# Rescheduling of the interleaved node-block work in the two edge passes: the `run_pass` turn order and the place of the vector engine's block in pass 1

A Trainium2 kernel in raw Bass, reviewed for correctness before it was run.

## The reference

~~~python
import numpy as np
import jax
import jax.numpy as jnp
def _softmax(x, axis=-1):
    return jax.nn.softmax(x, axis=axis)
def _gelu(x):
    return jax.nn.gelu(x, approximate=True)
def _silu(x):
    return jax.nn.silu(x)
def _sigmoid(x):
    return jax.nn.sigmoid(x)
def _layernorm(x, axis=-1, eps=1e-05):
    m = jnp.mean(x, axis=axis, keepdims=True)
    v = jnp.var(x, axis=axis, keepdims=True)
    return (x - m) / jnp.sqrt(v + eps)
def _scatter_add(tgt, idx, src, axis=0):
    return tgt.at[idx].add(src)
def _segment_sum(src, seg, n):
    return jax.ops.segment_sum(src, seg, n)
kernel_name = 'mk_gnn_resnorm_d2_gnn_r8_e47116'
def setup_inputs(seed: int=0):
    np.random.seed(seed)
    _w = jnp.asarray
    def _rec_inputs():
        import jax
        import jax.numpy as jnp
        _gk = jax.random.key(seed)
        x = -0.0001006 + 1 * jax.random.normal(jax.random.fold_in(_gk, 1), (6250, 96), jnp.float32)
        src = jax.random.randint(jax.random.fold_in(_gk, 2), (100000,), 0, 6250, jnp.int32)
        dst = jax.random.randint(jax.random.fold_in(_gk, 3), (100000,), 0, 6250, jnp.int32)
        _o = jnp.argsort(dst, stable=True)
        src = src[_o]
        dst = dst[_o]
        edge_attr_32 = 0.000196303 + 1.00016 * jax.random.normal(jax.random.fold_in(_gk, 11), (100000, 32), jnp.float32)
        edge_weight = jax.random.uniform(jax.random.fold_in(_gk, 13), (100000,), jnp.float32, 0.0, 1)
        return (x, src, dst, edge_attr_32, edge_weight)
    x, src, dst, edge_attr_32, edge_weight = _rec_inputs()
    def _L0_gnn_setup():
        import jax, jax.numpy as jnp
        import numpy as np
        N, E = (6250, 100000)
        ND, ED = (96, 32)
        def _gelu(x):
            return jax.nn.gelu(x, approximate=False)
        key = jax.random.key(seed)
        ks = jax.random.split(key, 16)
        s = lambda fan_in: 1.0 / np.sqrt(fan_in)
        inp = {'x': jax.random.normal(ks[0], (N, ND), jnp.float32), 'edge_index': jax.random.randint(ks[1], (2, E), 0, N, jnp.int32), 'edge_attr': jax.random.normal(ks[2], (E, ED), jnp.float32), 'mW1': jax.random.uniform(ks[3], (ND + ED, ND), jnp.float32, -s(ND + ED), s(ND + ED)), 'mb1': jnp.zeros((ND,), jnp.float32), 'mW2': jax.random.uniform(ks[4], (ND, ND), jnp.float32, -s(ND), s(ND)), 'mb2': jnp.zeros((ND,), jnp.float32), 'gW1': jax.random.uniform(ks[5], (ND + ED, ND), jnp.float32, -s(ND + ED), s(ND + ED)), 'gb1': jnp.zeros((ND,), jnp.float32), 'gW2': jax.random.uniform(ks[6], (ND, 1), jnp.float32, -s(ND), s(ND)), 'gb2': jnp.zeros((1,), jnp.float32), 'uW1': jax.random.uniform(ks[7], (2 * ND, ND), jnp.float32, -s(2 * ND), s(2 * ND)), 'ub1': jnp.zeros((ND,), jnp.float32), 'uW2': jax.random.uniform(ks[8], (ND, ND), jnp.float32, -s(ND), s(ND)), 'ub2': jnp.zeros((ND,), jnp.float32), 'ln_g': jnp.ones((ND,), jnp.float32), 'ln_b': jnp.zeros((ND,), jnp.float32)}
        return inp
    _L0_gnn_all = _L0_gnn_setup()
    _L0_gnn_in = {k: v for k, v in _L0_gnn_all.items() if k in ('mW1', 'mb1', 'mW2', 'mb2', 'gW1', 'gb1', 'gW2', 'gb2', 'uW1', 'ub1', 'uW2', 'ub2', 'ln_g', 'ln_b')}
    del _L0_gnn_all
    def _L1_gnn_setup():
        import jax, jax.numpy as jnp
        import numpy as np
        N_NODES = 6250
        N_EDGES = 100000
        D_IN = 96
        D_OUT = 96
        key = jax.random.key(seed)
        k1, k2, k3 = jax.random.split(key, 3)
        x = jax.random.normal(k1, (N_NODES, D_IN), dtype=jnp.float32)
        edge_index = jax.random.randint(k2, (2, N_EDGES), 0, N_NODES, dtype=jnp.int64)
        edge_weight = jnp.ones((N_EDGES,), dtype=jnp.float32)
        W = jax.random.normal(k3, (D_IN, D_OUT), dtype=jnp.float32) * (1.0 / np.sqrt(D_IN))
        b = jnp.zeros((D_OUT,), dtype=jnp.float32)
        return {'x': x, 'edge_index': edge_index, 'edge_weight': edge_weight, 'W': W, 'b': b}
    _L1_gnn_all = _L1_gnn_setup()
    _L1_gnn_in = {k: v for k, v in _L1_gnn_all.items() if k in ('W', 'b')}
    del _L1_gnn_all
    return {'x': x, 'src': src, 'dst': dst, 'edge_attr_32': edge_attr_32, 'edge_weight': edge_weight, 'L0_gnn_mW1': _L0_gnn_in['mW1'], 'L0_gnn_mb1': _L0_gnn_in['mb1'], 'L0_gnn_mW2': _L0_gnn_in['mW2'], 'L0_gnn_mb2': _L0_gnn_in['mb2'], 'L0_gnn_gW1': _L0_gnn_in['gW1'], 'L0_gnn_gb1': _L0_gnn_in['gb1'], 'L0_gnn_gW2': _L0_gnn_in['gW2'], 'L0_gnn_gb2': _L0_gnn_in['gb2'], 'L0_gnn_uW1': _L0_gnn_in['uW1'], 'L0_gnn_ub1': _L0_gnn_in['ub1'], 'L0_gnn_uW2': _L0_gnn_in['uW2'], 'L0_gnn_ub2': _L0_gnn_in['ub2'], 'L0_gnn_ln_g': _L0_gnn_in['ln_g'], 'L0_gnn_ln_b': _L0_gnn_in['ln_b'], 'L1_gnn_W': _L1_gnn_in['W'], 'L1_gnn_b': _L1_gnn_in['b']}
def reference(x, src, dst, edge_attr_32, edge_weight, L0_gnn_mW1, L0_gnn_mb1, L0_gnn_mW2, L0_gnn_mb2, L0_gnn_gW1, L0_gnn_gb1, L0_gnn_gW2, L0_gnn_gb2, L0_gnn_uW1, L0_gnn_ub1, L0_gnn_uW2, L0_gnn_ub2, L0_gnn_ln_g, L0_gnn_ln_b, L1_gnn_W, L1_gnn_b):
    import jax
    import jax.numpy as jnp
    def _L0_gnn_ref(x, edge_index, edge_attr, mW1, mb1, mW2, mb2, gW1, gb1, gW2, gb2, uW1, ub1, uW2, ub2, ln_g, ln_b):
        import jax, jax.numpy as jnp
        import numpy as np
        N, E = (6250, 100000)
        ND, ED = (96, 32)
        def _gelu(x):
            return jax.nn.gelu(x, approximate=False)
        src, dst = (edge_index[0], edge_index[1])
        edge_input = jnp.concatenate([x[src], edge_attr], axis=-1)
        messages = _gelu(edge_input @ mW1 + mb1) @ mW2 + mb2
        gates = jax.nn.sigmoid(_gelu(edge_input @ gW1 + gb1) @ gW2 + gb2)
        aggregated = jax.ops.segment_sum(messages * gates, dst, num_segments=x.shape[0])
        combined = jnp.concatenate([x, aggregated], axis=-1)
        update = _gelu(combined @ uW1 + ub1) @ uW2 + ub2
        h = x + update
        mu = jnp.mean(h, axis=-1, keepdims=True)
        var = jnp.mean(jnp.square(h - mu), axis=-1, keepdims=True)
        return (h - mu) * jax.lax.rsqrt(var + 1e-05) * ln_g + ln_b
    def _L1_gnn_ref(x, edge_index, edge_weight, W, b):
        import jax, jax.numpy as jnp
        import numpy as np
        N_NODES = 6250
        N_EDGES = 100000
        D_IN = 96
        D_OUT = 96
        N = x.shape[0]
        row, col = (edge_index[0], edge_index[1])
        loop = jnp.arange(N, dtype=edge_index.dtype)
        row = jnp.concatenate([row, loop])
        col = jnp.concatenate([col, loop])
        ew = jnp.concatenate([edge_weight, jnp.ones((N,), dtype=edge_weight.dtype)])
        deg = jax.ops.segment_sum(ew, col, num_segments=N)
        dinv = jnp.where(deg > 0, jax.lax.rsqrt(deg), 0.0)
        norm = dinv[row] * ew * dinv[col]
        h = x @ W
        msg = h[row] * norm[:, None]
        out = jax.ops.segment_sum(msg, col, num_segments=N)
        return out + b
    edge_index = jnp.stack([src, dst])
    x = _layernorm(x + _L0_gnn_ref(x, edge_index, edge_attr_32, L0_gnn_mW1, L0_gnn_mb1, L0_gnn_mW2, L0_gnn_mb2, L0_gnn_gW1, L0_gnn_gb1, L0_gnn_gW2, L0_gnn_gb2, L0_gnn_uW1, L0_gnn_ub1, L0_gnn_uW2, L0_gnn_ub2, L0_gnn_ln_g, L0_gnn_ln_b), axis=-1)
    x = _layernorm(x + _L1_gnn_ref(x, edge_index, edge_weight, L1_gnn_W, L1_gnn_b), axis=-1)
    return x
_drawn_inputs = setup_inputs
def setup_inputs(seed=0):
    import zlib
    import numpy as np
    out = dict(_drawn_inputs(seed))
    spreads = {'L0_gnn_mb1': (0.0, 0.428),
     'L0_gnn_mb2': (0.0, 0.1),
     'L0_gnn_gb1': (0.0, 2.0),
     'L0_gnn_ub1': (0.0, 0.314),
     'L0_gnn_ub2': (0.0, 0.1),
     'L0_gnn_ln_g': (1.0, 0.2),
     'L0_gnn_ln_b': (0.0, 0.1),
     'L1_gnn_b': (0.0, 0.1)}
    factors = {'edge_attr_32': 3.863, 'L0_gnn_gW1': 8.0, 'L0_gnn_gW2': 8.0}
    for name, (base, spread) in spreads.items():
        noise = np.random.default_rng([zlib.crc32(name.encode()), seed]).standard_normal(out[name].shape)
        drawn = base * np.exp(spread * noise) if base else spread * noise
        out[name] = jnp.asarray(drawn.astype(out[name].dtype))
    for name, factor in factors.items():
        out[name] = (out[name] * factor).astype(out[name].dtype)
    return out
~~~

## The kernel before

This version passed the check below.

~~~python
import concourse.bass as bass
from concourse import mybir
from contextlib import ExitStack
P = 128
N, E = 6250, 100000
ND, ED = 96, 32
TG = 8
GE = TG * P
TURNS = -(-E // (2 * GE))
NG = 2 * TURNS
NT = NG * TG
NB = -(-N // P)
NP = NB * P
W = 80
NW = -(-NP // W)
AW = NP + 2 * W
VC = ND + 2
HC = 2 * ND
SLOTS = 4
PAIRS = TURNS // 2
LAG = 2
SQUASH_AFTER = 1
EPS = 1e-5
ROOT_SEED = float(0x5F3759DF)
assert ND + ED == P and NB == TURNS == 2 * PAIRS + 1
def gnn_kernel(nc, t, out):
    fp32, i32, bf16 = mybir.dt.float32, mybir.dt.int32, mybir.dt.bfloat16
    ALU = mybir.AluOpType
    ACT = mybir.ActivationFunctionType
    AX = mybir.AxisListType.X
    ds = bass.ds
    x1s_table = nc.dram_tensor("x1s_table", [NP, ND], fp32, kind="Internal").ap()
    ctx = ExitStack()
    with ctx:
        def sb(name, shape, dt=fp32):
            return ctx.enter_context(nc.sbuf_tensor(name, shape, dt))
        def sem(name):
            return ctx.enter_context(nc.semaphore(name))
        ident = sb("ident", [P, P])
        before = sb("before", [P, NG])
        ones = sb("ones", [P, P])
        ones_b = sb("ones_b", [P, P], bf16)
        iota_w = sb("iota_w", [P, W])
        iota_i = sb("iota_i", [P, W], i32)
        win_i = sb("win_i", [P, NW], i32)
        win_off = sb("win_off", [P, NW])
        due_i = sb("due_i", [P, 1], i32)
        due = sb("due", [P, 1])
        pick_w = sb("pick_w", [P, 1])
        w1 = sb("w1", [P, HC])
        b1 = sb("b1", [3, 2, HC])
        b1_rest = sb("b1_rest", [3, 2, HC])
        b1_part = sb("b1_part", [3, 2, HC])
        b1_sum = sb("b1_sum", [3, 2, HC])
        b1_hi = sb("b1_hi", [3, 2, HC], bf16)
        b1_split = sb("b1_split", [P, 2, HC], bf16)
        gw2 = sb("gw2", [P, ND])
        gb2 = sb("gb2", [P, 1])
        half_gb2 = sb("half_gb2", [P, 1])
        mw2 = sb("mw2", [ND + 1, ND])
        uw1x = sb("uw1x", [ND + 1, ND])
        uw1a = sb("uw1a", [ND, ND])
        uw2 = sb("uw2", [ND + 1, ND])
        w_gcn = sb("w_gcn", [ND, ND])
        ln_g = sb("ln_g", [P, ND])
        ln_b = sb("ln_b", [P, ND])
        b_gcn = sb("b_gcn", [P, ND])
        dst_rows = sb("dst_rows", [NG, GE], i32)
        lo = sb("lo", [NG, 1])
        hi = sb("hi", [NG, 1])
        reach = sb("reach", [NG, 1])
        crossed = sb("crossed", [NG, NW])
        extra = sb("extra", [NG, 1])
        spread = sb("spread", [NG, 3 * NG + 1])
        lo_all = sb("lo_all", [P, NG])
        steer = sb("steer", [1, 3 * NG + 1], i32)
        dst_i = sb("dst_i", [P, NT], i32)
        dst_rel = sb("dst_rel", [P, NT])
        weight = sb("weight", [P, NT])
        x_t = sb("x_t", [ND + 1, NP])
        x_nat = sb("x_nat", [P, NB, ND])
        x1b = sb("x1b", [P, NB, ND])
        dinv = sb("dinv", [P, NB])
        acc1 = sb("acc1", [VC, AW])
        acc2 = sb("acc2", [ND, AW])
        idx = [sb(f"idx{v}", [P, TG], i32) for v in range(SLOTS)]
        rows = [sb(f"rows{v}", [P, TG, ND]) for v in range(SLOTS)]
        feat = [sb(f"feat{u}", [P, GE]) for u in range(2)]
        hid = [sb(f"hid{u}", [P, TG, HC]) for u in range(2)]
        vals = [sb(f"vals{u}", [P, TG, VC]) for u in range(2)]
        hot = [sb(f"hot{u}", [P, TG, W]) for u in range(2)]
        logit = [sb(f"logit{u}", [P, TG]) for u in range(2)]
        squash = [sb(f"squash{u}", [P, TG]) for u in range(2)]
        prod = sb("prod", [P, TG, ND])
        far_rel = sb("far_rel", [P, TG])
        far_hot = sb("far_hot", [P, TG, W])
        agg_t = sb("agg_t", [ND, P])
        upd_t = sb("upd_t", [ND + 1, P])
        wsum = sb("wsum", [P, P])
        h = sb("h", [P, ND])
        h_g = sb("h_g", [P, ND])
        h2 = sb("h2", [P, ND])
        h2_c = sb("h2_c", [P, ND])
        xs = sb("xs", [P, ND])
        y = sb("y", [P, ND])
        stats = sb("stats", [P, 2, 6])
        mv = sb("mv", [P, 2, 2])
        rin = sb("rin", [P, 3])
        root = sb("root", [P, 3])
        step = sb("step", [P, 3])
        deg = sb("deg", [P, 1])
        def psum(name):
            return ctx.enter_context(nc.psum_tensor(name, [P, 512], fp32))
        ps_xt = [psum(f"ps_xt{k}") for k in range(2)]
        ps_hid = [psum(f"ps_hid{k}") for k in range(2)]
        ps_win = [psum(f"ps_win{k}") for k in range(2)]
        ps_bt = psum("ps_bt")
        ps_bn = psum("ps_bn")
        s_win_in = sem("s_win_in")
        s_dst = sem("s_dst")
        s_w1 = sem("s_w1")
        s_wts = sem("s_wts")
        s_nodes = sem("s_nodes")
        s_const = sem("s_const")
        s_fill = sem("s_fill")
        s_chain = sem("s_chain")
        s_spread = sem("s_spread")
        s_bcast = sem("s_bcast")
        s_steer = sem("s_steer")
        s_bias = sem("s_bias")
        s_idx = [sem(f"s_idx{v}") for v in range(SLOTS)]
        s_edge = [sem(f"s_edge{u}") for u in range(2)]
        s_rows = [sem(f"s_rows{v}") for v in range(SLOTS)]
        s_xt = sem("s_xt")
        s_feat = sem("s_feat")
        s_pre = sem("s_pre")
        s_gelu = sem("s_gelu")
        s_logit = sem("s_logit")
        s_squash = sem("s_squash")
        s_vals = sem("s_vals")
        s_win = sem("s_win")
        s_acc = sem("s_acc")
        s_far_hot = sem("s_far_hot")
        s_far_win = sem("s_far_win")
        s_wsum = sem("s_wsum")
        s_agg = sem("s_agg")
        s_aggc = sem("s_aggc")
        s_upre = sem("s_upre")
        s_ugelu = sem("s_ugelu")
        s_upd = sem("s_upd")
        s_updr = sem("s_updr")
        s_xs = sem("s_xs")
        s_xst = sem("s_xst")
        s_xstc = sem("s_xstc")
        s_xsw = sem("s_xsw")
        s_idx2 = [sem(f"s_idx2{v}") for v in range(SLOTS)]
        s_rows2 = [sem(f"s_rows2{v}") for v in range(SLOTS)]
        s_hot2 = sem("s_hot2")
        s_win2 = [sem(f"s_win2{u}") for u in range(2)]
        s_acc2 = sem("s_acc2")
        s_far_hot2 = sem("s_far_hot2")
        s_far_win2 = sem("s_far_win2")
        s_sum2 = sem("s_sum2")
        s_fin = sem("s_fin")
        s_finr = sem("s_finr")
        s_y = sem("s_y")
        s_out = sem("s_out")
        def at(eng, place):
            return place if isinstance(place, int) else eng.snap(place)
        def wait(eng, s, count):
            if not isinstance(count, int) or count > 0:
                eng.wait_ge(s, count)
        def run_pass(eng, step_fn, block_a=None, block_b=None, lag_b=LAG + 1, close=None, finish=None):
            def second_part(b):
                if block_b is not None:
                    block_b(b)
            def turn(k, q, easy):
                i = 2 * k + q
                if not (isinstance(i, int) and i == 0):
                    step_fn(k, 2 * q, easy, None)
                if easy and not (isinstance(i, int) and i < lag_b):
                    second_part(i - lag_b)
                step_fn(k, 2 * q + 1, easy, None if not easy or (isinstance(i, int) and i < LAG) else i - LAG)
            step_fn(0, 0, True, None)
            eng.wait_ge(s_steer, 1)
            hard = eng.value_load(steer[0:1, 3 * NG:3 * NG + 1], min_val=0, max_val=NG * NW)
            with eng.If(hard < 1):
                for i in range(4):
                    turn(i // 2, i % 2, True)
                with eng.Fori(2, PAIRS) as k:
                    turn(k, 0, True)
                    turn(k, 1, True)
                turn(PAIRS, 0, True)
                if close is not None:
                    close(True)
                for b in range(TURNS - lag_b, NB - LAG - 1):
                    second_part(b)
                if block_a is not None:
                    for b in range(NB - LAG, NB):
                        block_a(b)
                        second_part(b - 1)
                    second_part(NB - 1)
                if finish is not None:
                    finish()
            with eng.Else():
                turn(0, 0, False)
                turn(0, 1, False)
                with eng.Fori(1, PAIRS) as k:
                    turn(k, 0, False)
                    turn(k, 1, False)
                turn(PAIRS, 0, False)
                if close is not None:
                    close(False)
                if block_a is not None:
                    block_a(0)
                    with eng.Fori(1, NB) as b:
                        block_a(b)
                        second_part(b - 1)
                    second_part(NB - 1)
                if finish is not None:
                    finish()
        def spaced(items):
            return items + [None] * (TG // 2 - len(items))
        src_view = t["src_t"].rearrange("p (g c) -> p g c", g=NG)
        edge_view = t["edge_t"].rearrange("f (g c) -> f g c", g=NG)
        x1s_view = x1s_table.rearrange("(b p) c -> p b c", p=P)
        out_view = out.rearrange("(b p) c -> p b c", p=P)
        def flat(ap):
            return ap.rearrange("p a b -> p (a b)")
        WTS = [(w1[:, 0:ND], t["mW1"]), (w1[:, ND:HC], t["gW1"]),
               (b1[:, 0, 0:ND], t["mb1_3"]), (b1[:, 0, ND:HC], t["gb1_3"]),
               (b1[:, 1, 0:ND], t["mb1_3"]), (b1[:, 1, ND:HC], t["gb1_3"]),
               (gw2[:, :], t["gW2"]), (gb2[:, :], t["gb2"]),
               (mw2[0:ND, :], t["mW2"]), (mw2[ND:ND + 1, :], t["mb2"]),
               (uw1x[0:ND, :], t["uW1"][0:ND, :]), (uw1x[ND:ND + 1, :], t["ub1"]),
               (uw1a[:, :], t["uW1"][ND:HC, :]),
               (uw2[0:ND, :], t["uW2"]), (uw2[ND:ND + 1, :], t["ub2"]),
               (w_gcn[:, :], t["W"]), (ln_g[:, :], t["ln_g"]), (ln_b[:, :], t["ln_b"]),
               (b_gcn[:, :], t["b"])]
        N_W1 = 6
        W1_LANDED, WTS_LANDED = 16 * N_W1, 16 * (len(WTS) - N_W1)
        block = ctx.enter_context(nc.Block())
        @block.sync
        def _(sp):
            def load_idx(g, v, sems):
                sp.dma_start(idx[v][:, :], src_view[:, ds(g, 1), :].rearrange("p o c -> p (o c)")).then_inc(sems[v], 16)
            def load1(k, v, easy, b):
                if isinstance(k, int) and k == 0:
                    return
                g = at(sp, SLOTS * k + v)
                sp.wait_ge(s_xt, 2 * g - 6)
                load_idx(g, v, s_idx)
            load_idx(0, 0, s_idx)
            load_idx(1, 1, s_idx)
            sp.dma_start(dst_rows[:, :], t["dst_rows"]).then_inc(s_win_in, 16)
            sp.dma_start(feat[0][ND:P, :], edge_view[:, 0, :]).then_inc(s_edge[0], 16)
            for dst, src in WTS[:N_W1]:
                sp.dma_start(dst, src).then_inc(s_w1, 16)
            load_idx(2, 2, s_idx)
            load_idx(3, 3, s_idx)
            sp.dma_start(dst_i[:, :], t["dst_t"]).then_inc(s_dst, 16)
            sp.dma_start(weight[:, :], t["weight_t"]).then_inc(s_dst, 16)
            for dst, src in WTS[N_W1:]:
                sp.dma_start(dst, src).then_inc(s_wts, 16)
            sp.dma_start(feat[1][ND:P, :], edge_view[:, 1, :]).then_inc(s_edge[1], 16)
            sp.dma_start(x_t[:, :], t["x_t"]).then_inc(s_nodes, 16)
            sp.dma_start(x_nat[:, :, :], t["x_nat"].rearrange("(b p) c -> p b c", p=P)).then_inc(s_nodes, 16)
            run_pass(sp, load1)
            def load2(k, v, easy, b):
                g = at(sp, SLOTS * k + v)
                if isinstance(k, int) and k == 0:
                    sp.wait_ge(s_xt, 2 * (NG - (NG - 1 - v) % SLOTS))
                else:
                    sp.wait_ge(s_win2[v % 2], 2 * k + v // 2 - 1)
                load_idx(g, v, s_idx2)
            run_pass(sp, load2)
        @block.gpsimd
        def _(pool):
            def gathers(landed, v, table, idx_sem, rows_sem, known):
                pool.wait_ge(*known)
                pool.wait_ge(idx_sem[v], landed)
                for k in range(TG):
                    nc.gpsimd.indirect_dma_start(
                        out=rows[v][:, k, :], out_offset=None, in_=table,
                        in_offset=bass.IndirectOffsetOnAxis(ap=idx[v][:, k:k + 1], axis=0)).then_inc(rows_sem[v], 16)
            def const(ins):
                ins.then_inc(s_const, 1)
                return 1
            n_const = 0
            gathers(16, 0, t["x_nat"], s_idx, s_rows, (s_idx[0], 16))
            n_const += const(nc.gpsimd.memset(ident[:, :], 0.0))
            n_const += const(nc.gpsimd.memset(ones[:, :], 1.0))
            n_const += const(nc.gpsimd.memset(ones_b[:, :], 1.0))
            n_const += const(nc.gpsimd.iota(iota_i[:, :], [[1, W]], base=0, channel_multiplier=0))
            n_const += const(nc.gpsimd.iota(win_i[:, :], [[W, NW]], base=0, channel_multiplier=0))
            n_const += const(nc.gpsimd.iota(due_i[:, :], [[0, 1]], base=-P * (LAG - 1), channel_multiplier=P // 2))
            pool.wait_ge(s_const, n_const)
            n_const += const(nc.gpsimd.affine_select(out=ident[:, :], in_=ident[:, :], compare_op=ALU.not_equal, fill=1.0,
                                                     base=0, pattern=[[-1, P]], channel_multiplier=1))
            n_const += const(nc.gpsimd.affine_select(out=before[:, :], in_=ones[:, 0:NG], compare_op=ALU.is_gt, fill=0.0,
                                                     base=0, pattern=[[1, NG]], channel_multiplier=-1))
            n_const += const(nc.gpsimd.affine_select(out=pick_w[:, :], in_=ones[:, 0:1], compare_op=ALU.is_gt, fill=0.0,
                                                     base=-ND, pattern=[[0, 1]], channel_multiplier=1))
            assert n_const == N_CONST
            for v in range(1, SLOTS):
                gathers(16, v, t["x_nat"], s_idx, s_rows, (s_idx[v], 16))
            with pool.Fori(32, 16 * PAIRS + 1, 16) as landed:
                for v in range(SLOTS):
                    gathers(landed, v, t["x_nat"], s_idx, s_rows, (s_idx[v], 16))
            for v in range(NG - SLOTS * PAIRS):
                gathers(16 * (PAIRS + 1), v, t["x_nat"], s_idx, s_rows, (s_idx[v], 16))
            pool.wait_ge(s_xsw, 16 * NB)
            with pool.Fori(16, 16 * PAIRS + 1, 16) as landed:
                for v in range(SLOTS):
                    gathers(landed, v, x1s_table, s_idx2, s_rows2, (s_xsw, 16 * NB))
            for v in range(NG - SLOTS * PAIRS):
                gathers(16 * (PAIRS + 1), v, x1s_table, s_idx2, s_rows2, (s_xsw, 16 * NB))
        @block.tensor
        def _(pe):
            pe.wait_ge(s_const, N_CONST)
            pe.wait_ge(s_spread, 1)
            nc.tensor.matmul(ps_bn[:, 0:3 * NG + 1], ones[0:NG, :], spread[:, :], start=True, stop=True).then_inc(s_bcast, 1)
            def window(g, u, easy, lhs, rws, acc_sem, win_sem, far_hot_sem, far_win_sem):
                wait(pe, acc_sem, g - 1)
                for k in range(TG):
                    mm = nc.tensor.matmul(ps_win[u][0:rws, 0:W], lhs[:, k, :], hot[u][:, k, :],
                                          start=(k == 0), stop=(k == TG - 1))
                mm.then_inc(win_sem, 1)
                if easy:
                    return
                more = pe.value_load(steer[0:1, ds(NG + g, 1)], min_val=0, max_val=NW - 1)
                with pe.If(more > 0):
                    done = pe.value_load(steer[0:1, ds(2 * NG + g, 1)], min_val=0, max_val=NW * NG)
                    with pe.Fori(1, more + 1) as w:
                        pe.wait_ge(far_hot_sem, done + w)
                        for k in range(TG):
                            mm = nc.tensor.matmul(ps_win[u][0:rws, 0:W], lhs[:, k, :], far_hot[:, k, :],
                                                  start=(k == 0), stop=(k == TG - 1))
                        mm.then_inc(far_win_sem, 1)
            def window1(g, u, easy):
                pe.wait_ge(s_vals, g + 1)
                window(g, u, easy, vals[u], VC, s_acc, s_win, s_far_hot, s_far_win)
            def transposes(k, v):
                g = SLOTS * k + v
                pe.wait_ge(s_rows[v], 16 * TG * (k + 1))
                for m in range(TG):
                    if m % 4 == 0:
                        wait(pe, s_feat, 2 * g - 1 + m // 4)
                    mm = nc.tensor.transpose(ps_xt[m // 4][0:ND, P * (m % 4):P * (m % 4 + 1)], rows[v][:, m, :], ident[:, :])
                    if m % 4 == 3:
                        mm.then_inc(s_xt, 1)
            def step1(k, v, easy, b):
                g, u = SLOTS * k + v, v % 2
                if isinstance(g, int) and g == 0:
                    transposes(0, 0)
                if not (isinstance(g, int) and g == NG - 1):
                    transposes(k + (v + 1) // SLOTS, (v + 1) % SLOTS)
                beside = [] if b is None else [lambda: agg(b), None, lambda: upd_in(b), lambda: upd_out(b)]
                for j, also in enumerate(spaced(beside)):
                    if j == 0:
                        if isinstance(g, int) and g == 0:
                            pe.wait_ge(s_w1, W1_LANDED)
                            pe.wait_ge(s_bias, 1)
                        pe.wait_ge(s_edge[u], 16 * (2 * k + v // 2 + 1))
                    if j % 2 == 0:
                        pe.wait_ge(s_feat, 2 * g + j // 2 + 1)
                    wait(pe, s_gelu, 4 * g + j - 1)
                    nc.tensor.matmul(ps_hid[j % 2][:, 0:2 * HC], ones_b[:, :], flat(b1_split[:, :, :]), start=True, stop=False)
                    for q in range(2):
                        m = 2 * j + q
                        mm = nc.tensor.matmul(ps_hid[j % 2][:, HC * q:HC * (q + 1)], feat[u][:, P * m:P * (m + 1)], w1[:, :],
                                              start=False, stop=(q == 1))
                    mm.then_inc(s_pre, 1)
                    if also is not None:
                        also()
                if not (isinstance(g, int) and g == 0):
                    window1(g - 1, 1 - u, easy)
            def close1(easy):
                window1(NG - 1, 1, easy)
            def agg(b):
                if isinstance(b, int) and b >= NB - LAG:
                    pe.wait_ge(s_acc, NG)
                else:
                    pe.wait_ge(s_acc, 2 * b + 2 * LAG)
                if isinstance(b, int) and b == 0:
                    pe.wait_ge(s_wts, WTS_LANDED)
                    pe.wait_ge(s_nodes, 32)
                    pe.wait_ge(s_fill, 1)
                wait(pe, s_xstc, b - 1)
                nc.tensor.matmul(ps_bt[0:ND, 0:P], mw2[:, :], acc1[0:ND + 1, ds(P * b, P)], start=True, stop=True).then_inc(s_agg, 1)
            def upd_in(b):
                pe.wait_ge(s_aggc, b + 1)
                nc.tensor.matmul(ps_bt[0:ND, P:2 * P], uw1x[:, :], x_t[:, ds(P * b, P)], start=True, stop=False)
                nc.tensor.matmul(ps_bt[0:ND, P:2 * P], uw1a[:, :], agg_t[:, :], start=False, stop=True).then_inc(s_upre, 1)
                wait(pe, s_updr, b)
                pe.wait_ge(s_wsum, b + 1)
                nc.tensor.matmul(ps_bn[:, ND:ND + 1], wsum[ND:VC, :], pick_w[ND:VC, :], start=True, stop=True)
            def upd_out(b):
                pe.wait_ge(s_ugelu, b + 1)
                nc.tensor.matmul(ps_bn[:, 0:ND], upd_t[:, :], uw2[:, :], start=True, stop=True).then_inc(s_upd, 1)
            def block1a(b):
                agg(b)
                upd_in(b)
                upd_out(b)
            def block1b(b):
                wait(pe, s_xstc, b)
                pe.wait_ge(s_xs, b + 1)
                nc.tensor.transpose(ps_bt[0:ND, 2 * P:3 * P], xs[:, :], ident[:, :]).then_inc(s_xst, 1)
            run_pass(pe, step1, block1a, block1b, LAG + 2, close=close1)
            def step2(k, v, easy, b):
                g, u = SLOTS * k + v, v % 2
                pe.wait_ge(s_rows2[v], 16 * TG * (k + 1))
                pe.wait_ge(s_hot2, g + 1)
                window(g, u, easy, rows[v], ND, s_acc2, s_win2[u], s_far_hot2, s_far_win2)
                if b is not None:
                    block2(b)
            def block2(b):
                pe.wait_ge(s_sum2, b + 1)
                wait(pe, s_finr, b)
                nc.tensor.matmul(ps_bn[:, 0:ND], agg_t[:, :], w_gcn[:, :], start=True, stop=True).then_inc(s_fin, 1)
            run_pass(pe, step2, block2)
        @block.scalar
        def _(act):
            def copy_rows(g, u):
                for m in range(2):
                    act.wait_ge(s_xt, 2 * g + m + 1)
                    nc.scalar.activation(feat[u][0:ND, 4 * P * m:4 * P * (m + 1)], ps_xt[m][0:ND, :], ACT.Copy).then_inc(s_feat, 1)
            def step1(k, v, easy, b):
                g, u = SLOTS * k + v, v % 2
                if isinstance(g, int) and g == 0:
                    copy_rows(0, 0)
                if not (isinstance(g, int) and g == NG - 1):
                    copy_rows(g + 1, 1 - u)
                wait(act, s_vals, g - 1)
                beside = [] if b is None else [lambda: copy_sums(b), None, lambda: upd_gelu(b)]
                for j, also in enumerate(spaced(beside)):
                    act.wait_ge(s_pre, 4 * g + j + 1)
                    nc.scalar.activation(flat(hid[u][:, 2 * j:2 * j + 2, :]), ps_hid[j % 2][:, 0:2 * HC], ACT.Gelu).then_inc(s_gelu, 1)
                    if j == SQUASH_AFTER and not (isinstance(g, int) and g == 0):
                        squash1(g - 1, 1 - u)
                    if also is not None:
                        also()
                if not (isinstance(g, int) and g >= NG - 2):
                    act.dma_start(feat[u][ND:P, :], edge_view[:, ds(g + 2, 1), :].rearrange("p o c -> p (o c)")).then_inc(s_edge[u], 16)
            def squash1(g, u):
                act.wait_ge(s_logit, g + 1)
                nc.scalar.activation(squash[u][:, :], logit[u][:, :], ACT.Tanh, bias=half_gb2[:, :], scale=0.5).then_inc(s_squash, 1)
            def close1(easy):
                squash1(NG - 1, 1)
            def copy_sums(b):
                wait(act, s_upd, b)
                act.wait_ge(s_agg, b + 1)
                nc.scalar.activation(agg_t[:, :], ps_bt[0:ND, 0:P], ACT.Copy).then_inc(s_aggc, 1)
                nc.scalar.activation(wsum[ND:VC, :], acc1[ND:VC, ds(P * b, P)], ACT.Copy).then_inc(s_wsum, 1)
            def upd_gelu(b):
                act.wait_ge(s_upre, b + 1)
                nc.scalar.activation(upd_t[0:ND, :], ps_bt[0:ND, P:2 * P], ACT.Gelu).then_inc(s_ugelu, 1)
            def block1a(b):
                copy_sums(b)
                upd_gelu(b)
            def block1b(b):
                b = at(act, b)
                act.wait_ge(s_xs, b + 1)
                act.dma_start(x1s_view[:, ds(b, 1), :], xs[:, :].rearrange("p (o c) -> p o c", o=1)).then_inc(s_xsw, 16)
                act.wait_ge(s_xst, b + 1)
                nc.scalar.activation(acc2[:, ds(P * b, P)], ps_bt[0:ND, 2 * P:3 * P], ACT.Copy).then_inc(s_xstc, 1)
            run_pass(act, step1, block1a, block1b, LAG + 2, close=close1)
            def step2(k, v, easy, b):
                if b is not None:
                    block2(b)
            def block2(b):
                if isinstance(b, int) and b >= NB - LAG:
                    act.wait_ge(s_acc2, NG)
                else:
                    act.wait_ge(s_acc2, 2 * b + 2 * LAG)
                wait(act, s_fin, b)
                nc.scalar.activation(agg_t[:, :], acc2[:, ds(P * b, P)], ACT.Copy).then_inc(s_sum2, 1)
            def block2b(b):
                b = at(act, b)
                act.wait_ge(s_y, b + 1)
                act.dma_start(out_view[:, ds(b, 1), :], y[:, :].rearrange("p (o c) -> p o c", o=1)).then_inc(s_out, 16)
            run_pass(act, step2, block2, block2b)
            act.wait_ge(s_out, 16 * NB)
        @block.vector
        def _(dve):
            nc.vector.memset(b1_split[:, :, :], 0.0)
            nc.vector.memset(acc2[:, NP:AW], 0.0)
            nc.vector.memset(rin[:, :], 1.0)
            nc.vector.memset(upd_t[ND:ND + 1, :], 1.0).then_inc(s_fill, 1)
            chain = [0]
            def link(ins):
                chain[0] += 1
                ins.then_inc(s_chain, 1)
                dve.wait_ge(s_chain, chain[0])
            dve.wait_ge(s_win_in, 16)
            nc.vector.tensor_reduce(lo[:, :], dst_rows[:, :], AX, ALU.min)
            link(nc.vector.tensor_reduce(hi[:, :], dst_rows[:, :], AX, ALU.max))
            link(nc.vector.tensor_tensor(reach[:, :], hi[:, :], lo[:, :], ALU.subtract))
            dve.wait_ge(s_const, N_CONST)
            nc.vector.tensor_copy(iota_w[:, :], iota_i[:, :])
            nc.vector.tensor_copy(due[:, :], due_i[:, :])
            link(nc.vector.tensor_copy(win_off[:, :], win_i[:, :]))
            link(nc.vector.tensor_scalar(crossed[:, 1:NW], win_off[0:NG, 1:NW], reach[:, :], None, ALU.is_le))
            link(nc.vector.tensor_reduce(extra[:, :], crossed[:, 1:NW], AX, ALU.add))
            nc.vector.tensor_scalar(spread[:, 0:NG], ident[0:NG, 0:NG], lo[:, :], None, ALU.mult)
            nc.vector.tensor_scalar(spread[:, NG:2 * NG], ident[0:NG, 0:NG], extra[:, :], None, ALU.mult)
            nc.vector.scalar_tensor_tensor(spread[:, 3 * NG:3 * NG + 1], lo[:, :], due[0:NG, :], extra[:, :],
                                           ALU.is_lt, ALU.add)
            nc.vector.tensor_scalar(spread[:, 2 * NG:3 * NG], before[0:NG, :], extra[:, :], None, ALU.mult).then_inc(s_spread, 1)
            dve.wait_ge(s_bcast, 1)
            nc.vector.tensor_copy(steer[0:1, :], ps_bn[0:1, 0:3 * NG + 1])
            link(nc.vector.tensor_copy(lo_all[:, :], ps_bn[:, 0:NG]))
            dve.wait_ge(s_dst, 32)
            link(nc.vector.tensor_tensor(dst_rel[:, :].rearrange("p (g k) -> p g k", k=TG),
                                         dst_i[:, :].rearrange("p (g k) -> p g k", k=TG),
                                         lo_all[:, :].rearrange("p (g o) -> p g o", o=1).to_broadcast([P, NG, TG]),
                                         ALU.subtract))
            dve.wait_ge(s_w1, W1_LANDED)
            rest = b1
            for k in range(3):
                link(nc.vector.tensor_copy(b1_hi[:, :, :], rest[:, :, :]))
                link(nc.vector.tensor_scalar(b1_part[:, :, :], b1_hi[:, :, :], ident[0:3, k:k + 1], None, ALU.mult))
                if k == 0:
                    link(nc.vector.tensor_copy(b1_sum[:, :, :], b1_part[:, :, :]))
                else:
                    link(nc.vector.tensor_tensor(b1_sum[:, :, :], b1_sum[:, :, :], b1_part[:, :, :], ALU.add))
                link(nc.vector.tensor_tensor(b1_rest[:, :, :], rest[:, :, :], b1_hi[:, :, :], ALU.subtract))
                rest = b1_rest
            link(nc.vector.tensor_copy(b1_split[0:3, :, :], b1_sum[:, :, :]))
            nc.vector.memset(step[:, 0:1], 0.0).then_inc(s_bias, 1)
            dve.wait_ge(s_wts, WTS_LANDED)
            link(nc.vector.tensor_scalar(half_gb2[:, :], gb2[:, :], 0.5, None, ALU.mult))
            nc.vector.memset(step[:, 1:2], 0.0).then_inc(s_steer, 1)
            nc.vector.memset(acc1[:, :], 0.0)
            def over_window(ap):
                return ap.rearrange("p (k o) -> p k o", o=1).to_broadcast([P, TG, W])
            def one_hot(place, rel):
                return nc.vector.tensor_tensor(
                    place[:, :, :], over_window(rel),
                    iota_w[:, :].rearrange("p (o w) -> p o w", o=1).to_broadcast([P, TG, W]), ALU.is_equal)
            def weigh_hot(place, g):
                return nc.vector.tensor_tensor(place[:, :, :], place[:, :, :], over_window(weight[:, ds(TG * g, TG)]), ALU.mult)
            def take_window(acc, rws, g, u, easy, win_sem, win_count, acc_sem, far_hot_sem, far_win_sem, weigh):
                first_node = dve.value_load(steer[0:1, ds(g, 1)], min_val=0, max_val=NP - 1)
                nc.vector.drain()
                dve.wait_ge(win_sem, win_count)
                added = nc.vector.tensor_tensor(acc[0:rws, ds(first_node, W)], acc[0:rws, ds(first_node, W)],
                                                ps_win[u][0:rws, 0:W], ALU.add)
                if easy:
                    added.then_inc(acc_sem, 1)
                    return
                more = dve.value_load(steer[0:1, ds(NG + g, 1)], min_val=0, max_val=NW - 1)
                with dve.If(more > 0):
                    done = dve.value_load(steer[0:1, ds(2 * NG + g, 1)], min_val=0, max_val=NW * NG)
                    with dve.Fori(1, more + 1) as w:
                        nc.vector.drain()
                        nc.vector.tensor_scalar(far_rel[:, :], dst_rel[:, ds(TG * g, TG)], win_off[:, ds(w, 1)], None,
                                                ALU.subtract)
                        nc.vector.drain()
                        if weigh:
                            one_hot(far_hot, far_rel[:, :])
                            nc.vector.drain()
                            weigh_hot(far_hot, g).then_inc(far_hot_sem, 1)
                        else:
                            one_hot(far_hot, far_rel[:, :]).then_inc(far_hot_sem, 1)
                        dve.wait_ge(far_win_sem, done + w)
                        node = nc.s_assert_within(dve.snap(first_node + w * W), 0, AW - W)
                        nc.vector.tensor_tensor(acc[0:rws, ds(node, W)], acc[0:rws, ds(node, W)],
                                                ps_win[u][0:rws, 0:W], ALU.add)
                nc.vector.drain()
                nc.vector.memset(far_rel[:, 0:1], 0.0).then_inc(acc_sem, 1)
            def rsqrt(a, z):
                v, r, s = rin[:, a:z], root[:, a:z], step[:, a:z]
                nc.vector.drain()
                nc.vector.tensor_scalar(s.bitcast(i32), v.bitcast(i32), 1, None, ALU.logical_shift_right)
                nc.vector.drain()
                nc.vector.tensor_scalar(r.bitcast(i32), s.bitcast(i32), -1.0, ROOT_SEED, ALU.mult, ALU.add)
                for _ in range(3):
                    nc.vector.drain()
                    nc.vector.scalar_tensor_tensor(s, r, -0.5, r, ALU.mult, ALU.mult)
                    nc.vector.drain()
                    nc.vector.tensor_tensor(s, s, v, ALU.mult)
                    nc.vector.drain()
                    nc.vector.scalar_tensor_tensor(r, s, 1.5, r, ALU.add, ALU.mult)
                nc.vector.drain()
            def window1(g, u, easy):
                take_window(acc1, VC, g, u, easy, s_win, g + 1, s_acc, s_far_hot, s_far_win, False)
            def gate1(g, u):
                dve.wait_ge(s_squash, g + 1)
                nc.vector.tensor_scalar(vals[u][:, :, ND:ND + 1], squash[u][:, :].rearrange("p (k o) -> p k o", o=1),
                                        0.5, 0.5, ALU.mult, ALU.add)
                nc.vector.drain()
                nc.vector.tensor_tensor(vals[u][:, :, 0:ND], hid[u][:, :, 0:ND],
                                        vals[u][:, :, ND:ND + 1].to_broadcast([P, TG, ND]), ALU.mult).then_inc(s_vals, 1)
            def step1(k, v, easy, b):
                g, u = SLOTS * k + v, v % 2
                if not (isinstance(g, int) and g < 2):
                    window1(g - 2, u, easy)
                one_hot(hot[u], dst_rel[:, ds(TG * g, TG)])
                nc.vector.tensor_copy(vals[u][:, :, ND + 1:VC], weight[:, ds(TG * g, TG)].rearrange("p (k o) -> p k o", o=1))
                if not (isinstance(g, int) and g == 0):
                    gate1(g - 1, 1 - u)
                dve.wait_ge(s_gelu, 4 * g + 4)
                nc.vector.tensor_tensor(prod[:, :, :], hid[u][:, :, ND:HC],
                                        gw2[:, :].rearrange("p (o c) -> p o c", o=1).to_broadcast([P, TG, ND]), ALU.mult)
                nc.vector.drain()
                nc.vector.tensor_reduce(logit[u][:, :], prod[:, :, :], AX, ALU.add).then_inc(s_logit, 1)
                if b is not None:
                    block1a(b)
            def close1(easy):
                window1(NG - 2, 0, easy)
                gate1(NG - 1, 1)
                window1(NG - 1, 1, easy)
            def block1(b, first, second):
                here, last = ds(b, 1), ds(b - 1, 1)
                row = lambda a, where: a[:, where, :].rearrange("p o c -> p (o c)")
                nc.vector.drain()
                if second:
                    nc.vector.bn_stats(stats[:, 1, :], h2[:, :])
                if first:
                    if isinstance(b, int) and b == 0:
                        dve.wait_ge(s_nodes, 32)
                    dve.wait_ge(s_upd, b + 1)
                    nc.vector.tensor_tensor(h[:, :], row(x_nat, here), ps_bn[:, 0:ND], ALU.add)
                    nc.vector.tensor_scalar(deg[:, :], ps_bn[:, ND:ND + 1], 1.0, 0.0, ALU.add, ALU.is_gt)
                    nc.vector.tensor_scalar(rin[:, 2:3], ps_bn[:, ND:ND + 1], 1.0, 1e-30, ALU.add, ALU.max).then_inc(s_updr, 1)
                    nc.vector.tensor_tensor(row(x1b, here), row(x_nat, here), ln_b[:, :], ALU.add)
                    nc.vector.drain()
                    nc.vector.bn_stats(stats[:, 0, :], h[:, :])
                nc.vector.drain()
                if first:
                    nc.vector.bn_aggr(mv[:, 0, :], stats[:, 0, :])
                if second:
                    nc.vector.bn_aggr(mv[:, 1, :], stats[:, 1, :])
                nc.vector.drain()
                lo_col, hi_col = (0 if first else 1), (2 if second else 1)
                nc.vector.tensor_scalar(rin[:, lo_col:hi_col].rearrange("p (k o) -> p k o", o=1),
                                        mv[:, lo_col:hi_col, 1:2], EPS, None, ALU.add)
                if first:
                    nc.vector.scalar_tensor_tensor(h_g[:, :], h[:, :], mv[:, 0, 0:1], ln_g[:, :], ALU.subtract, ALU.mult)
                if second:
                    nc.vector.tensor_scalar(h2_c[:, :], h2[:, :], mv[:, 1, 0:1], None, ALU.subtract)
                rsqrt(lo_col, 3 if first else 2)
                if second:
                    wait(dve, s_xst, b - 1)
                    wait(dve, s_xsw, 16 * b - 16)
                    nc.vector.tensor_scalar(xs[:, :], h2_c[:, :], root[:, 1:2], dinv[:, last], ALU.mult,
                                            ALU.mult).then_inc(s_xs, 1)
                    nc.vector.scalar_tensor_tensor(row(x1b, last), h2_c[:, :], root[:, 1:2], b_gcn[:, :], ALU.mult, ALU.add)
                if first:
                    nc.vector.tensor_tensor(dinv[:, here], root[:, 2:3], deg[:, :], ALU.mult)
                    nc.vector.scalar_tensor_tensor(h2[:, :], h_g[:, :], root[:, 0:1], row(x1b, here), ALU.mult, ALU.add)
            def block1a(b):
                block1(b, True, not (isinstance(b, int) and b == 0))
            def finish1():
                block1(NB, False, True)
            run_pass(dve, step1, block1a, close=close1, finish=finish1)
            dve.wait_ge(s_xstc, NB)
            def step2(k, v, easy, b):
                g, u = SLOTS * k + v, v % 2
                one_hot(hot[u], dst_rel[:, ds(TG * g, TG)])
                nc.vector.drain()
                weigh_hot(hot[u], g).then_inc(s_hot2, 1)
                if not (isinstance(g, int) and g == 0):
                    take_window(acc2, ND, g - 1, 1 - u, easy, s_win2[1 - u], 2 * k + v // 2 + u, s_acc2, s_far_hot2, s_far_win2, True)
                if b is not None:
                    block2(b)
            def close2(easy):
                take_window(acc2, ND, NG - 1, 1, easy, s_win2[1], TURNS, s_acc2, s_far_hot2, s_far_win2, True)
            def block2(b):
                here = ds(b, 1)
                nc.vector.drain()
                dve.wait_ge(s_fin, b + 1)
                nc.vector.scalar_tensor_tensor(h[:, :], ps_bn[:, 0:ND], dinv[:, here], x1b[:, here, :].rearrange("p o c -> p (o c)"),
                                               ALU.mult, ALU.add).then_inc(s_finr, 1)
                nc.vector.drain()
                nc.vector.bn_stats(stats[:, 0, :], h[:, :])
                nc.vector.drain()
                nc.vector.bn_aggr(mv[:, 0, :], stats[:, 0, :])
                nc.vector.drain()
                nc.vector.tensor_scalar(rin[:, 0:1], mv[:, 0, 1:2], EPS, None, ALU.add)
                rsqrt(0, 1)
                wait(dve, s_out, 16 * b)
                nc.vector.tensor_scalar(y[:, :], h[:, :], mv[:, 0, 0:1], root[:, 0:1], ALU.subtract, ALU.mult).then_inc(s_y, 1)
            run_pass(dve, step2, block2, close=close2)
N_CONST = 9
def kernel(**inputs):
    import numpy as np
    import concourse.bacc as bacc
    from concourse import mybir as mb
    from concourse.bass_utils import run_bass_kernel_spmd
    a = {k.replace("L0_gnn_", "").replace("L1_gnn_", ""): np.asarray(v) for k, v in inputs.items()}
    EPAD = NT * P
    def by_tile(v, fill):
        full = np.full((EPAD,), fill, v.dtype)
        full[:E] = v
        return full.reshape(NT, P).T
    x = np.zeros((NP, ND), np.float32)
    x[:N] = a["x"]
    edge = np.zeros((EPAD, ED), np.float32)
    edge[:E] = a["edge_attr_32"]
    dst = np.full((EPAD,), N, np.int32)
    dst[:E] = a["dst"]
    rep = lambda v, n=P: np.broadcast_to(v.reshape(1, -1), (n, v.size))
    arrays = {
        "x_t": np.concatenate([x.T, np.ones((1, NP), np.float32)]),
        "x_nat": x,
        "src_t": by_tile(a["src"].astype(np.int32), 0),
        "dst_t": by_tile(a["dst"].astype(np.int32), N),
        "dst_rows": dst.reshape(NG, GE),
        "weight_t": by_tile(a["edge_weight"], 0),
        "edge_t": edge.T,
        "mW1": a["mW1"], "gW1": a["gW1"], "mb1_3": rep(a["mb1"], 3), "gb1_3": rep(a["gb1"], 3),
        "gW2": rep(a["gW2"]), "gb2": rep(a["gb2"]),
        "mW2": a["mW2"], "mb2": a["mb2"].reshape(1, ND),
        "uW1": a["uW1"], "ub1": a["ub1"].reshape(1, ND), "uW2": a["uW2"], "ub2": a["ub2"].reshape(1, ND),
        "W": a["W"], "ln_g": rep(a["ln_g"]), "ln_b": rep(a["ln_b"]), "b": rep(a["b"]),
    }
    arrays = {f"in_{k}": np.ascontiguousarray(v) for k, v in arrays.items()}
    nc = bacc.Bacc("TRN2", target_bir_lowering=False, num_devices=1)
    t = {k[3:]: nc.dram_tensor(k, v.shape, mb.dt.from_np(v.dtype), kind="ExternalInput").ap() for k, v in arrays.items()}
    out = nc.dram_tensor("out_nodes", (NP, ND), mb.dt.float32, kind="ExternalOutput").ap()
    gnn_kernel(nc, t, out)
    r = run_bass_kernel_spmd(nc, [arrays], core_ids=[0])
    return r.results[0]["out_nodes"][:N]
~~~

## The change

The change moves the vector engine's per-block layer-norm work in pass 1 from the end of an odd step to the middle of the next even step. There it fills the time before the GELU outputs are needed. A new `beside` argument to `run_pass` selects which step of a turn carries the block and derives the block's lag from that. The second part of a block, the transpose and table write, now follows both steps of its turn, so that it comes after the later vector block that feeds it.

~~~diff
--- before.py
+++ after.py
@@ -169,19 +169,21 @@
             return place if isinstance(place, int) else eng.snap(place)
         def wait(eng, s, count):
             if not isinstance(count, int) or count > 0:
                 eng.wait_ge(s, count)
-        def run_pass(eng, step_fn, block_a=None, block_b=None, lag_b=LAG + 1, close=None, finish=None):
+        def run_pass(eng, step_fn, block_a=None, block_b=None, lag_b=LAG + 1, beside=1, close=None, finish=None):
             def second_part(b):
                 if block_b is not None:
                     block_b(b)
+            lag_a = LAG + 1 - beside
             def turn(k, q, easy):
                 i = 2 * k + q
+                block = None if not easy or (isinstance(i, int) and i < lag_a) else i - lag_a
                 if not (isinstance(i, int) and i == 0):
-                    step_fn(k, 2 * q, easy, None)
+                    step_fn(k, 2 * q, easy, None if beside else block)
+                step_fn(k, 2 * q + 1, easy, block if beside else None)
                 if easy and not (isinstance(i, int) and i < lag_b):
                     second_part(i - lag_b)
-                step_fn(k, 2 * q + 1, easy, None if not easy or (isinstance(i, int) and i < LAG) else i - LAG)
             step_fn(0, 0, True, None)
             eng.wait_ge(s_steer, 1)
             hard = eng.value_load(steer[0:1, 3 * NG:3 * NG + 1], min_val=0, max_val=NG * NW)
             with eng.If(hard < 1):
@@ -195,9 +197,9 @@
                     close(True)
                 for b in range(TURNS - lag_b, NB - LAG - 1):
                     second_part(b)
                 if block_a is not None:
-                    for b in range(NB - LAG, NB):
+                    for b in range(NB - lag_a, NB):
                         block_a(b)
                         second_part(b - 1)
                     second_part(NB - 1)
                 if finish is not None:
@@ -599,15 +601,15 @@
                 one_hot(hot[u], dst_rel[:, ds(TG * g, TG)])
                 nc.vector.tensor_copy(vals[u][:, :, ND + 1:VC], weight[:, ds(TG * g, TG)].rearrange("p (k o) -> p k o", o=1))
                 if not (isinstance(g, int) and g == 0):
                     gate1(g - 1, 1 - u)
+                if b is not None:
+                    block1a(b)
                 dve.wait_ge(s_gelu, 4 * g + 4)
                 nc.vector.tensor_tensor(prod[:, :, :], hid[u][:, :, ND:HC],
                                         gw2[:, :].rearrange("p (o c) -> p o c", o=1).to_broadcast([P, TG, ND]), ALU.mult)
                 nc.vector.drain()
                 nc.vector.tensor_reduce(logit[u][:, :], prod[:, :, :], AX, ALU.add).then_inc(s_logit, 1)
-                if b is not None:
-                    block1a(b)
             def close1(easy):
                 window1(NG - 2, 0, easy)
                 gate1(NG - 1, 1)
                 window1(NG - 1, 1, easy)
@@ -653,9 +655,9 @@
             def block1a(b):
                 block1(b, True, not (isinstance(b, int) and b == 0))
             def finish1():
                 block1(NB, False, True)
-            run_pass(dve, step1, block1a, close=close1, finish=finish1)
+            run_pass(dve, step1, block1a, beside=0, close=close1, finish=finish1)
             dve.wait_ge(s_xstc, NB)
             def step2(k, v, easy, b):
                 g, u = SLOTS * k + v, v % 2
                 one_hot(hot[u], dst_rel[:, ds(TG * g, TG)])
~~~

## The check

The check is the build for the chip, then a run in the instruction-level simulator with its race detector on. The run must end, and the outputs must be finite and agree with the reference within bounds. The ways it can end:

A. it passes
B. a data race: two accesses to the same memory (SBUF, PSUM or DRAM) that nothing orders, a PSUM bank conflict among them
C. a semaphore race: a wait that different increments can meet, or an increment or clear that is not ordered with a wait and can change what the wait sees
D. deadlock or hang: instructions wait on each other for ever, whether the build finds the cycle, the simulator stops, or the run times out
E. NaN or inf turns up in an output or on the way
F. wrong values: finite, but they differ from the reference by more than the check allows
G. a read of memory that was never written or still holds another tile's data, or an access out of bounds
H. the build refuses the kernel: no space, an operand or instruction that the hardware rules do not allow, or a check of the builder such as low-precision accumulation
I. the chip stops the program with an error

## The review, before the run

**Which path runs.** There are 16 edges per node, so a group of 1024 edges spans about 64 nodes with a deviation of about 2. `W = 80` covers that. `due` is 64g - 128, while `lo` is near 64g and strays by a few tens of nodes at most. So `hard` is 0 and the easy branch runs, which is the branch this change reorders.

**Pass 1, tensor engine against `s_xstc` (least trust).** PE still calls `run_pass(pe, step1, block1a, block1b, LAG + 2, close=close1)`. Hence `beside=1`, `lag_a=2` and `lag_b=4`. In turn i the odd step carries block i-2, and `second_part(i - lag_b)` now follows that step. Before, it stood between the two steps.

Inside the odd step, `agg(b)` executes `wait(pe, s_xstc, b - 1)` with b = i-2, so it needs i-3 increments. The only increment of `s_xstc` is the ACT copy in `block1b`, one per block, after `act.wait_ge(s_xst, b + 1)`. The only increment of `s_xst` is PE's own transpose in PE's `block1b`. Before turn i's second part, PE has run `block1b` for blocks 0 to i-5, which is i-4 increments. The wait asks for one more than can exist.

With numbers:
- Turns 2 and 3 have b = 0 and 1, with counts -1 and 0, and `wait` drops both.
- Turn 4 is the first trip of `Fori(2, PAIRS)`, with k=2 and q=0. Step 9 calls `agg(2)`, which waits for `s_xstc >= 1`.
- `block1b(0)` has i - 4 = 0, so it belongs to turn 4, and PE reaches it only after step 9. The static turns skip it because `i < lag_b`.

PE therefore waits for the result of an instruction later in its own stream. In the old order `block1b(0)` preceded step 9, and the count was met exactly.

ACT closes a second cycle. Its step 9 runs `copy_sums(2)`, which waits for `s_agg >= 3` from that same `agg(2)`. ACT's `block1b(0)` also comes after its step 9.

DVE does reach `s_xs = 1` in step 8. It finishes `window1(7)` in step 9, so the wait for `s_acc >= 8` is met. It then stops in `gate1(8)`, because `squash1(8)` lies behind ACT's blocked `copy_sums(2)`. Nothing else can release PE.

**Earlier turns.** DVE block 0 is in step 6 and needs `s_upd >= 1`, which PE gives in step 5. PE's `upd_in(1)` in step 7 needs `s_updr >= 1`, which DVE gives in step 6. No stall occurs before turn 4.

**DVE move itself.** `block1` touches neither `prod`, `hid` nor `vals`, and it opens with a drain. Block 0 stays static at i = 3, so the `b == 0` cases hold. Block 1 now falls in the loop, where its waits on `s_xst` and `s_xsw` have a run-time count of 0 and are met. Turns give blocks 0 to 45, and `range(NB - lag_a, NB)` gives 46 to 48. Each block is done once.

**Tail on PE and ACT.** Second parts 0 to 44 fall in turns, 45 in the extra loop and 46 to 48 with the last blocks. The counts agree.

**Memory before the stall.** `ps_bt` is rewritten by `agg(1)` only after `s_ugelu >= 1`. `ps_bn` is guarded by `s_updr`. `agg_t` and `wsum` are guarded by `s_upd`. `acc1` reads wait for `s_acc >= 2b + 4`. No unordered pair was found.

**Pass 2.** ACT's `block2b(b-1)` now follows `block2(b)` in the same turn. `block2(b)` needs `s_acc2 >= 2b+4` and `s_fin >= b`. DVE supplies that `s_acc2` count in step 2b+4, before its own wait on `s_out`. No cycle is found there.

**Build.** Shapes, allocations and dtypes are unchanged, and loop indices stay in range.

Chances: A 2%, B 2%, C 1%, D 93%, E 0.5%, F 0.5%, G 0.5%, H 0.5%, I 0%.

Forecast: D

## The result

The version deadlocked.

~~~text
DeadlockException: Deadlock detected!
simulate(): machine quiescent with 7 timeline(s) still parked — deadlock:
  core 0 I-3592: parked on SemWait { wait: SyncWait { sync_type: semaphore, id: 134, ant_name: Some("s_agg"), wait_mode: sem_ge_reg, wait_value: None, wait_reg: Some("Activation_tmp_3589") }, receive_overhead_ns: 8 }
  core 0 I-4689: parked on SemWait { wait: SyncWait { sync_type: semaphore, id: 127, ant_name: Some("s_squash"), wait_mode: sem_ge_reg, wait_value: None, wait_reg: Some("DVE_tmp_4677") }, receive_overhead_ns: 7 }
  core 0 I-4690: parked on DeviceAcquire { device: Engine { engine: DVE, component: WAIT_STAGE }, role: OTHER, parts: DeviceParts { mask: 65535, mode: 0 } }
  core 0 I-556: parked on SemWait { wait: SyncWait { sync_type: semaphore, id: 115, ant_name: Some("s_idx3"), wait_mode: sem_ge_reg, wait_value: None, wait_reg: Some("Pool_Pool___fori_470_i_snap_473") }, receive_overhead_ns: 8 }
  core 0 I-7884: parked on SemWait { wait: SyncWait { sync_type: semaphore, id: 122, ant_name: Some("s_xt"), wait_mode: sem_ge_reg, wait_value: None, wait_reg: Some("SP_tmp_147") }, receive_overhead_ns: 0 }
  core 0 I-7913: parked on SemWait { wait: SyncWait { sync_type: semaphore, id: 142, ant_name: Some("s_xstc"), wait_mode: sem_ge_reg, wait_value: None, wait_reg: Some("PE_tmp_1268") }, receive_overhead_ns: 12 }
  core 0 I-8043: parked on DeviceAcquire { device: Engine { engine: Activation, component: WAIT_STAGE }, role: OTHER, parts: DeviceParts { mask: 65535, mode: 0 } }
  Core 0: PE waits for ACT, ACT waits for PE.
  The program has branches, so an instruction said to be still to come may never run.
  Core 0: PE is stuck at I-7913 (FusedRegOps, just before kernel.py:392): s_xstc (Sem142) is 0 and must be >= 1. ACT I-3642 (Activation, kernel.py:468) would add 1, but comes 17 instructions after I-3592, where ACT is stuck; 8 more instructions would add to it.
  Core 0: ACT is stuck at I-3592 (Activation, kernel.py:455): s_agg (Sem134) is 2 and must be >= 3. PE I-1277 (Matmult, kernel.py:392) would add 1, but comes 1 instruction after I-7913, where PE is stuck; 6 more instructions would add to it.
  Core 0: SP is stuck at I-7884 (FusedRegOps, just before kernel.py:248): s_xt (Sem122) is 22 and must be >= 24. PE I-1175 (Matmult, kernel.py:351) adds 1 on each pass of its loop, and PE is stuck in that loop at I-7913; 25 more instructions would add to it.
[cut]
~~~

## The repair

A later version passed the same check. Against the failing version:

~~~diff
--- before.py
+++ after.py
@@ -357,7 +357,7 @@
                     transposes(0, 0)
                 if not (isinstance(g, int) and g == NG - 1):
                     transposes(k + (v + 1) // SLOTS, (v + 1) % SLOTS)
-                beside = [] if b is None else [lambda: agg(b), None, lambda: upd_in(b), lambda: upd_out(b)]
+                beside = [] if b is None else [lambda: agg(b, b - LAG), None, lambda: upd_in(b), lambda: upd_out(b)]
                 for j, also in enumerate(spaced(beside)):
                     if j == 0:
                         if isinstance(g, int) and g == 0:
@@ -379,7 +379,7 @@
                     window1(g - 1, 1 - u, easy)
             def close1(easy):
                 window1(NG - 1, 1, easy)
-            def agg(b):
+            def agg(b, copied):
                 if isinstance(b, int) and b >= NB - LAG:
                     pe.wait_ge(s_acc, NG)
                 else:
@@ -388,7 +388,7 @@
                     pe.wait_ge(s_wts, WTS_LANDED)
                     pe.wait_ge(s_nodes, 32)
                     pe.wait_ge(s_fill, 1)
-                wait(pe, s_xstc, b - 1)
+                wait(pe, s_xstc, copied)
                 nc.tensor.matmul(ps_bt[0:ND, 0:P], mw2[:, :], acc1[0:ND + 1, ds(P * b, P)], start=True, stop=True).then_inc(s_agg, 1)
             def upd_in(b):
                 pe.wait_ge(s_aggc, b + 1)
@@ -401,7 +401,7 @@
                 pe.wait_ge(s_ugelu, b + 1)
                 nc.tensor.matmul(ps_bn[:, 0:ND], upd_t[:, :], uw2[:, :], start=True, stop=True).then_inc(s_upd, 1)
             def block1a(b):
-                agg(b)
+                agg(b, b - 1)
                 upd_in(b)
                 upd_out(b)
             def block1b(b):
~~~

## Which parts matter

Each of these was run through the same check:

- the repair without its part at lines 391 to 391 (from `wait(pe, s_xstc, b - 1)`) of the failing version: deadlocked, as before

## Why

**The fault.** In `turn` the change moves `second_part(i - lag_b)` from between the two steps of a turn to after the odd step. The tensor engine's `agg(b)` keeps its old count, `wait(pe, s_xstc, b - 1)`. PE and ACT call `run_pass` for pass 1 with the default `beside=1` and `LAG + 2`, so `lag_a` is 2 and `lag_b` is 4. In turn i the odd step therefore carries block b = i - 2, and `block1b(i - 4)` now comes behind it.

**The count.** When PE reaches `agg(b)` in turn i, it has issued `block1b` for blocks 0 to i - 5, which is i - 4 = b - 2 transposes. `s_xstc` rises only by the ACT copy in `block1b`, one per block, and that copy waits for the matching PE transpose through `s_xst`. At most b - 2 increments can exist, and the wait asks for b - 1. In turns 2 and 3 the counts are -1 and 0, which `wait` drops. The first real demand is in turn 4 (k=2, q=0), step 9: `agg(2)` needs `s_xstc` at 1.

**Code order on each engine.**
- PE: `agg(2)` in step 9, then `block1b(0)`, which raises `s_xst`.
- ACT: `copy_sums(2)` in step 9, which waits for `s_agg` at 3, then `block1b(0)`, which raises `s_xstc`.

PE at `agg(2)` waits for an ACT copy that stands after ACT's `copy_sums(2)`. ACT at `copy_sums(2)` waits for the matmul that stands just after PE's blocked wait. Even without ACT's stop, that copy needs a PE transpose which comes later in PE's own stream.

The tool agrees: `s_xstc (Sem142) is 0 and must be >= 1` and `s_agg (Sem134) is 2 and must be >= 3`. `s_xt` at 22 is eleven groups of two, and step 9 transposes group 10, the eleventh. SP waits for 24, which is `2 * g - 6` for g = 15. DVE is parked on `s_squash`; its `gate1(8)` in step 9 needs ACT's `squash1(8)`, which lies behind `copy_sums(2)`. These others are consequences.

**The repair.** `agg` takes the count as an argument. The interleaved call passes `b - LAG`, which is b - 2, exactly the number of transposes PE has issued by then. The changed `wait(pe, s_xstc, copied)` decides the result: without that part the version deadlocked as before. The new signature and the interleaved call only carry the value there. `agg(b, b - 1)` in `block1a` keeps the old count, because there `second_part(b - 2)` has already run before `block_a(b)`.

This cures the fault and does not weaken a guard. `agg` writes `ps_bt`, and ACT reads the transposed block from other columns of the same tensor, which fills one bank. The wait keeps those two apart. With b - 2 it still covers every transpose issued so far, and the later version passed with the race detector on.

**Not part of the fault.** The move of `block1a(b)` inside DVE's `step1`, `beside=0` for DVE, and the `lag_a` tail all remain in the passing version.

**Not settled.** Putting `second_part` back before the odd step was not run. PE stopped at the `s_xstc` wait with `s_xt` at only 22, which places the run in the interleaved loop, so the failing run says nothing of the `Else` branch.

## On a chip

On a chip this would hang too, since PE and ACT each wait for an increment that only later code, behind the other's wait, can make. That rests on the code and on the Trainium skill's page "Debugging Trainium Hangs", which names an unsatisfiable set of semaphore waits as a cause of kernel hangs; no chip run is shown.

## The review in hindsight

The review was right in letter, place and number. The deciding step was to count producers as well as waiters: "Before turn i's second part, PE has run `block1b` for blocks 0 to i-5, which is i-4 increments. The wait asks for one more than can exist." It then found the first trip where `wait` no longer drops the count, turn 4 and step 9, and the second cycle through `copy_sums(2)` and `s_agg >= 3`. Both values stand in the tool's message. Its account of DVE stopping in `gate1(8)` fits the `s_squash` line.

One thing it left out: it does not say what `wait(pe, s_xstc, b - 1)` guards. The line orders PE's write of `ps_bt` after ACT's copy out of the same bank. Naming that would have shown that the count can drop by one without opening a bank conflict.

## What to carry to other kernels

When a call moves within a software-pipelined loop, recount every semaphore wait whose producer lies in the moved call, on every engine that shares the schedule, including engines the change was not aimed at. Compare the wait's number with the increments that can exist at that point in code order, and find the first trip in which a guard such as `count > 0` no longer drops it. If a count must go down, name what the wait protects and check that the lower count still covers every use issued so far. A helper called from both an interleaved loop and a plain tail may need a different count in each.
